# A change to a kernel

A Trainium2 kernel in raw Bass. Each change is traced through the code before it is run; then its result is given, and at the end why.

## The inputs

From the reference program:

~~~python
kernel_name = 'mk_audio_tower_d2_tok_audfeat1024_r4_da7015'
~~~

The reference program's inputs, by name, type and shape:

~~~text
x: float32 [64, 125, 256]
L0_tok_q: float32 [4, 256]
L0_tok_Wk: float32 [256, 256]
L0_tok_Wv: float32 [256, 256]
L0_attn_W_w: float32 [768, 256]
L0_attn_W_b: float32 [768]
L0_attn_proj_w: float32 [256, 256]
L0_attn_proj_b: float32 [256]
L0_attn_ln_g: float32 [256]
L0_attn_ln_b: float32 [256]
L0_attn_rpb: float32 [1023, 16]
L0_ffn_ln_gamma: float32 [256]
L0_ffn_ln_beta: float32 [256]
L0_ffn_router_w: float32 [256, 8]
L0_ffn_gate_up_w: float32 [8, 256, 2048]
L0_ffn_down_w: float32 [8, 1024, 256]
L0_ffn_shared_gate_up_w: float32 [256, 512]
L0_ffn_shared_down_w: float32 [256, 256]
L1_attn_norm_w: float32 [256]
L1_attn_v_w: float32 [256, 256]
L1_attn_v_b: float32 [256]
L1_attn_mx_w: float32 [896, 256]
L1_attn_mx_b: float32 [896]
L1_attn_h_w: float32 [256, 256]
L1_attn_h_b: float32 [256]
L1_attn_gamma: float32 [2, 128]
L1_attn_beta: float32 [2, 128]
L1_attn_alpha_rb: float32 [1, 128]
L1_attn_beta_rb: float32 [1, 128]
L1_attn_xproj_w: float32 [48, 256]
L1_attn_dt_w: float32 [256, 16]
L1_attn_dt_b: float32 [256]
L1_attn_A_log: float32 [256, 16]
L1_attn_D_p: float32 [256]
L1_ffn_ln1_g: float32 [256]
L1_ffn_ln1_b: float32 [256]
L1_ffn_ln2_g: float32 [256]
L1_ffn_ln2_b: float32 [256]
L1_ffn_w_qkv: float32 [256, 768]
L1_ffn_w_o: float32 [256, 256]
L1_ffn_w_gate: float32 [256, 8]
L1_ffn_w1: float32 [8, 256, 1024]
L1_ffn_b1: float32 [8, 1024]
L1_ffn_w2: float32 [8, 1024, 256]
L1_ffn_b2: float32 [8, 256]
~~~

## The kernel

This version passes the check below. Parts that the changes do not touch are left out, as marked.

~~~python
from contextlib import ExitStack
import numpy as np
import concourse.bass as bass
from concourse import mybir
F32 = mybir.dt.float32
U32 = mybir.dt.uint32
I32 = mybir.dt.int32
ALU = mybir.AluOpType
ACT = mybir.ActivationFunctionType
AX = mybir.AxisListType
P = 128
D = 256
KD = D // P
CLIPS, FRAMES, WIN = 64, 125, 8
S = 16
TOK = CLIPS * S
T = TOK // P
HALF = TOK // 2
HT = T // 2
POOL_HEADS = 4
H, HD = 16, 16
G = 4
E = 8
F = 1024
FB = F // P
FS = 256
Z = 128
NS = 16
DTR = 16
EPS = 1e-5
NEG = -1e30
TOP = 2
STEPS = TOP * TOK // P + E - 1
assert STEPS % 2 == 1
def layout(sizes):
    at, out = 0, {}
    for name, n in sizes:
        out[name] = (at, at + n)
        at += n
    return out, at
TOK_PACK, TOK_N = layout([("wk", KD * D), ("q", KD * POOL_HEADS), ("wv", KD * D), ("ident", P), ("tri", P), ("ones", P), ("steps", STEPS)])
L0_PACK, L0_N = layout([
    ("wq", KD * 512), ("wk", KD * 512), ("wv", KD * D), ("wo", KD * D), ("bq", G), ("bk", G),
    ("rel", H * 32), ("mask32", 32), ("ln_g", D), ("ln_b", D), ("gamma", KD), ("beta", KD),
    ("router", KD * E), ("sgu", KD * 2 * FS), ("sdn", FS // P * D), ("iota", E)])
GA_PACK, GA_N = layout([
# ... lines 47 to 49 left out
L1_PACK, L1_N = layout([
    ("wq", KD * 512), ("wk", KD * 512), ("wv", KD * D), ("wo", KD * D), ("g1", KD), ("b1", KD),
    ("g2", KD), ("b2", KD), ("router", KD * E), ("eb1", E * FB), ("eb2", D)])
ROW_PACK, ROW_N = layout([
    ("one", P), ("wv", D), ("wo", D), ("v", D), ("u", D), ("hx", D), ("h", D)])
def tower(nc, x, tok_w, l0_w, ga_w, l1_w, rows_w, moe0_gu, moe0_dn, moe1_up, moe1_dn, out, sorted_x, sorted_y):
    ctx = ExitStack()
    with ctx:
        def sb(name, cols, rows=P, dt=F32):
            return ctx.enter_context(nc.sbuf_tensor(name, [rows, cols], dt))
        def sem(name):
            return ctx.enter_context(nc.semaphore(name))
# ... lines 62 to 76 left out
        ssum = sb("ssum", 2 * H)
        tsc = sb("tsc", 2 * WIN * POOL_HEADS)
        tmx = sb("tmx", 2 * POOL_HEADS)
        tsum = sb("tsum", 2 * POOL_HEADS)
# ... lines 81 to 88 left out
        both = sb("both", T * E)
# ... lines 90 to 104 left out
        def rows3(a):
            return a[:, 0:T * D].rearrange("p (t d) -> p t d", t=T)
# ... lines 107 to 112 left out
        BUFS = (2, 3)
# ... lines 114 to 138 left out
        xwT = fm[:, 0:4096].rearrange("p (b w n) -> p b w n", b=2, w=2 * WIN)
        plT = fm[:, 4096:4608].rearrange("p (b k n) -> p b k n", b=2, k=KD)
        pooled = fm[:, 4608:5120].rearrange("p (b d) -> p b d", b=2)
        scan4 = fm[:, :].rearrange("p (a k n) -> p a k n", a=4, k=KD)
        dA, dBu, hs, hC = scan4[:, 0], scan4[:, 1], scan4[:, 2], scan4[:, 3]
# ... lines 144 to 151 left out
        xd = sb("xd", TOK, rows=48)
        def part(tensor, where, name, k=None, rows=P):
            a, b = where[name]
            ap = tensor[0:rows, a:b]
            return ap.rearrange("p (k n) -> p k n", k=k) if k else ap
        ident = part(tok_c, TOK_PACK, "ident")
        w0 = {n: part(l0_c, L0_PACK, n, k) for n, k in (
            ("wq", KD), ("wk", KD), ("wv", KD), ("wo", KD), ("bq", None), ("bk", None), ("mask32", None),
            ("ln_g", None), ("ln_b", None), ("gamma", None), ("beta", None), ("router", KD), ("sgu", KD),
            ("sdn", FS // P), ("iota", None))}
        rel = part(l0_c, L0_PACK, "rel").rearrange("p (h c) -> p h c", c=32)
        w1 = {n: part(l0_c, L1_PACK, n, k) for n, k in (
            ("wq", KD), ("wk", KD), ("wv", KD), ("wo", KD), ("g1", None), ("b1", None), ("g2", None),
            ("b2", None), ("router", KD), ("eb1", E))}
        eb2 = part(l0_c, L1_PACK, "eb2", rows=32)
# ... lines 167 to 174 left out
        ps = ctx.enter_context(nc.psum_tensor("ps", [P, 8, 512], F32))
# ... lines 176 to 180 left out
        qk_sum, qk_ready = sem("qk_sum"), sem("qk_ready")
        xw_turned, xw_copied, tok_scored, tok_shift = (sem(n) for n in ("xw_turned", "xw_copied", "tok_scored", "tok_shift"))
        tok_exp, tok_pooled, pool_turned, pool_copied = (sem(n) for n in ("tok_exp", "tok_pooled", "pool_turned", "pool_copied"))
        tok_out, h_ready, h_shifted = sem("tok_out"), sem("h_ready"), sem("h_shifted")
        var_ready, rstd_ready, normed, turned, cols_ready = (sem(n) for n in ("var_ready", "rstd_ready", "normed", "turned", "cols_ready"))
        qv_filled, qv_taken, k_filled, k_taken = (sem(n) for n in ("qv_filled", "qv_taken", "k_filled", "k_taken"))
# ... lines 187 to 215 left out
        XG_PARTS = ((0, 2), (2, 8), (8, STEPS + 1))
        NORM_SCALE = {1: (w0["gamma"], w0["beta"]), 2: (ga["norm"], None), 3: (w1["g1"], w1["b1"]), 4: (w1["g2"], w1["b2"])}
        @block.sync
        def _(sp):
            W = ((gu_w, moe0_gu), (up_w, moe1_up))
            def load_expert(n, e, b):
                sbuf, dram = W[n]
                dn = (moe0_dn, moe1_dn)[n]
                ix = bass.ds(e, 1)
                sp.dma_start(sbuf[:, b], dram[ix].rearrange("o p k f -> p (o k) f")).then_inc(expert_in[b], 16)
                sp.dma_start(dn_w[n][:, b], dn[ix].rearrange("o p f d -> p (o f) d")).then_inc(expert_in[b], 16)
            def loaded(n, b, count):
                sp.wait_ge(expert_in[b], count * 32 + (E // BUFS[0] * 32 if n and b < BUFS[0] else 0))
                sp.sem_inc(moe["expert_ready"], 1)
            def first_experts(n):
                if n == 1:
                    sp.wait_ge(moe["y_filled"], STEPS + 1)
                for b in range(BUFS[n]):
                    load_expert(n, b, b)
                for b in range(BUFS[n]):
                    loaded(n, b, 1)
# ... lines 237 to 241 left out
                def follow(e, b, count):
                    end = sp.value_load(ends[0:1, bass.ds(e, 1)], min_val=0, max_val=STEPS)
                    sp.wait_ge(moe["y_filled"], n * (STEPS + 1) + (end + 1))
                    load_expert(n, e + BUFS[n], b)
                    loaded(n, b, count)
# ... lines 247 to 259 left out
            for n in range(2):
                sp.dma_start(sorted_x[n].rearrange("(s p) d -> p s d", p=P),
                             zero[:, :].unsqueeze(1).to_broadcast([P, STEPS + 1, D])).then_inc(zeroed, 16)
            sp.wait_ge(tok_pooled, T)
            first_experts(0)
            serve_experts(0)
# ... lines 266 to 273 left out
            sp.wait_ge(out_done, 32)
        @block.tensor
        def _(pe):
            def mm(o, a, b, start, stop_, **kw):
                return nc.tensor.matmul(o, a, b, start=start, stop=stop_, **kw)
            def turn_cols(n):
                src = xh if n == 0 else ya
                for half in range(2):
                    pe.wait_ge(normed, n * T + HT * (half + 1))
                    for k in range(KD):
                        for i in range(HT):
                            last = nc.tensor.transpose(ps[:, 2 * half + k, P * i:P * i + P],
                                                       src[:, HT * half + i, P * k:P * k + P], ident)
                        last.then_inc(turned, 1)
            def project(n, w, bias):
                jd, ja = n * 16, n * 8
                for half in range(2):
# ... lines 291 to 305 left out
                    for t in range(HT * half, HT * half + HT):
                        pe.wait_ge(qv_taken, jd - 1)
                        o = ps[:, 4 + jd % 2, 0:D]
                        for k in range(KD):
                            last = mm(o, xc[:, k, P * t:P * t + P], w["wv"][:, k, :], k == 0, k == 1 and not bias)
                        if bias:
                            last = mm(o, row["one"], row["wv"], False, True)
                        last.then_inc(qv_filled, 1)
                        jd += 1
            def attend(n, w, bias):
                pe.wait_ge(qv_taken, 16 * (n + 1))
                pe.wait_ge(k_taken, 8 * (n + 1))
                b0 = n * T
                def scores(t):
                    if t >= 1:
                        pe.wait_ge(score_taken, b0 + t)
                    for m in range(G):
                        for g in range(G):
                            for j in range(G):
                                tok = slice(P * t + 32 * g, P * t + 32 * g + 32)
                                c = 32 * m
                                last = mm(ps[32 * g:32 * g + 32, j, c:c + 32], qc[32 * j:32 * j + 32, m, tok],
                                          kc[32 * j:32 * j + 32, m, tok], True, True)
                    last.then_inc(scored, 1)
                def mix(t):
                    pe.wait_ge(probs_ready, b0 + t + 1)
                    if t >= 2:
                        pe.wait_ge(mix_copied, b0 + t - 1)
                    for hh in range(H):
                        for g in range(G):
                            c = HD * hh
                            q = slice(32 * g, 32 * g + 32)
                            last = mm(ps[q, 4 + t % 2, c:c + HD], pT[q, t % 2, (hh % G) * G + hh // G, :],
                                      v[q, t, HD * hh:HD * hh + HD], True, True)
                    last.then_inc(mixed, 1)
                def turn_mix(t):
                    pe.wait_ge(mix_copied, b0 + t + 1)
                    if t >= 1:
                        pe.wait_ge(mixT_copied, b0 + t)
                    for k in range(KD):
                        last = nc.tensor.transpose(ps[:, 6, P * k:P * k + P], ya[:, t, P * k:P * k + P], ident)
                    last.then_inc(mix_turned, 1)
                def out_proj(t):
                    pe.wait_ge(mixT_copied, b0 + t + 1)
                    if t >= 1:
                        pe.wait_ge(resid_ready, b0 + t)
                    o = ps[:, 7, 0:D]
                    for k in range(KD):
                        last = mm(o, oT[:, t % 2, k, :], w["wo"][:, k, :], k == 0, k == 1 and not bias)
                    if bias:
                        last = mm(o, row["one"], row["wo"], False, True)
                    last.then_inc(projected, 1)
                for i in range(T + 4):
                    if i < T:
                        scores(i)
                    if 2 <= i <= T + 1:
                        mix(i - 2)
                    if 3 <= i <= T + 2:
                        turn_mix(i - 3)
                    if i >= 4:
                        out_proj(i - 4)
            def route(n, w):
                pe.wait_ge(cols_ready, (1, 4)[n] * 4 + 4)
                for t in range(T):
                    for k in range(KD):
                        last = mm(ps[:, 4, E * t:E * t + E], xc[:, k, P * t:P * t + P], w["router"][:, k, :], k == 0, k == 1)
                last.then_inc(routed, 1)
            def rank(n):
                pe.wait_ge(both_ready, n + 1)
                o = ps[:, 5, 0:T * E]
                for j in range(1, T):
                    mm(o[:, j * E:], ones, both[:, 0:(T - j) * E], j == 1, False, skip_group_check=True)
                mm(o, part(tok_c, TOK_PACK, "tri"), both[:, :], False, True, skip_group_check=True)
                for t in range(T):
                    last = mm(ps[:, 6, 0:E], ones, both[:, t * E:(t + 1) * E], t == 0, t == T - 1)
                last.then_inc(ranked, 1)
            def experts(n):
                w_in = (gu_w, up_w)[n]
                def turn_x(s, b):
                    pe.wait_ge(moe["xg_now_ready"], n * (STEPS + 1) + (s + 1))
                    for k in range(KD):
                        last = nc.tensor.transpose(ps[:, 6, P * k:P * k + P], xg_now[:, b, P * k:P * k + P], ident)
                    last.then_inc(moe["xg_turned"], 1)
                def hidden(s, b, first):
# ... lines 390 to 403 left out
                def turn_hidden(s, j, first):
                    pe.wait_ge(moe["hid_ready"], n * 2 * STEPS + (s * 2 + (j + 1)))
                    if not first:
                        pe.wait_ge(moe["hidT_ready"], n * 2 * STEPS + (s * 2 + (j - 1)))
                    for i in range(4):
                        last = nc.tensor.transpose(ps[:, 4 + j, P * i:P * i + P], hid[:, j, P * i:P * i + P], ident)
                    last.then_inc(moe["hid_turned"], 1)
                def down(s, b):
                    buf = pe.value_load(step_b[0:1, bass.ds(s, 1)], min_val=0, max_val=BUFS[n] - 1)
                    pe.wait_ge(moe["hidT_ready"], n * 2 * STEPS + (s * 2 + 2))
                    pe.wait_ge(moe["y_taken"], n * (STEPS + 1) + (s + 1))
                    w = dn_w[n][:, bass.ds(buf, 1)]
                    for f in range(FB):
                        last = mm(ps[:, 7, 0:D], hidT[:, b, f, :], w[:, :, f, :].rearrange("p o d -> p (o d)"), f == 0, f == FB - 1)
                    last.then_inc(moe["y_filled"], 1)
                pe.wait_ge(slots_ready, n + 1)
                pe.sem_inc(moe["y_filled"], 1)
                turn_x(0, 0)
                hidden(0, 0, True)
                turn_hidden(0, 0, True)
                turn_x(1, 1)
                turn_hidden(0, 1, True)
                with pe.Fori(0, STEPS // 2) as it:
                    for u in range(2):
                        s, b = it * 2 + (u + 1), (u + 1) % 2
                        hidden(s, b, False)
                        turn_hidden(s, 0, False)
                        turn_x(s + 1, 1 - b)
                        down(it * 2 + u, 1 - b)
                        turn_hidden(s, 1, False)
                down(STEPS - 1, (STEPS - 1) % 2)
            pe.wait_ge(w_tok, 16)
            ones = part(tok_c, TOK_PACK, "ones")
            wk = part(tok_c, TOK_PACK, "wk", KD)
            qh = part(tok_c, TOK_PACK, "q", KD)
            wv = part(tok_c, TOK_PACK, "wv", KD)
            for m in range(KD):
                for k in range(KD):
                    last = mm(ps[:, 7, POOL_HEADS * m:POOL_HEADS * m + POOL_HEADS], wk[:, k, P * m:P * m + P], qh[:, k, :], k == 0, k == 1)
            last.then_inc(qk_sum, 1)
            for i in range(T + 2):
                if i < T:
                    pe.wait_ge(x_in[i], 16)
                    for b in range(4):
                        if i >= 1:
                            pe.wait_ge(xw_copied, 4 * (i - 1) + b + 1)
                        for c in range(4):
                            w, k = 2 * b + c // 2, c % 2
                            last = nc.tensor.transpose(ps[:, b, P * c:P * c + P], frames[:, i, w, P * k:P * k + P], ident)
                        last.then_inc(xw_turned, 1)
                if i >= 2:
                    t = i - 2
                    pe.wait_ge(tok_pooled, t + 1)
                    if t >= 1:
                        pe.wait_ge(pool_copied, t)
                    for k in range(KD):
                        last = nc.tensor.transpose(ps[:, 5, P * k:P * k + P], pooled[:, t % 2, P * k:P * k + P], ident)
                    last.then_inc(pool_turned, 1)
                if i < T:
                    if i == 0:
                        pe.wait_ge(qk_ready, 1)
                    pe.wait_ge(xw_copied, 4 * (i + 1))
                    if i >= 1:
                        pe.wait_ge(tok_shift, i)
                    for w in range(WIN):
                        for k in range(KD):
                            last = mm(ps[:, 4, POOL_HEADS * w:POOL_HEADS * w + POOL_HEADS], xwT[:, i % 2, 2 * w + k, :],
                                      qk[:, POOL_HEADS * k:POOL_HEADS * k + POOL_HEADS], k == 0, k == 1)
                    last.then_inc(tok_scored, 1)
                if i >= 2:
                    t = i - 2
                    pe.wait_ge(pool_copied, t + 1)
                    if t >= 2:
                        pe.wait_ge(h_ready, t - 1)
                    for k in range(KD):
                        last = mm(ps[:, 6, D * (t % 2):D * (t % 2) + D], plT[:, t % 2, k, :], wv[:, k, :], k == 0, k == 1)
                    last.then_inc(tok_out, 1)
            pe.wait_ge(w_l0, 32)
            turn_cols(0)
            project(0, w0, True)
            attend(0, w0, True)
            turn_cols(1)
            route(0, w0)
            rank(0)
            for half in range(2):
                tok = slice(HALF * half, HALF * half + HALF)
                for fb in range(FS // P):
                    n = 2 * half + fb
                    if n >= 2:
                        pe.wait_ge(sh_hid, n - 1)
                    for part_, bank in ((0, n % 2), (1, 2 + n % 2)):
                        for k in range(KD):
                            c = FS * part_ + P * fb
                            if n < 2 and k == 0 and part_ == 0:
                                pe.wait_ge(cols_ready, 8)
                            last = mm(ps[:, bank, :], w0["sgu"][:, k, c:c + P], xc[:, k, tok], k == 0, k == 1)
                    last.then_inc(sh_filled, 1)
                for fb in range(FS // P):
                    pe.wait_ge(sh_hid, 2 * half + fb + 1)
                    if half == 0 and fb == 0:
                        pe.wait_ge(slots_ready, 1)
                    for i in range(HT):
                        o = ps[:, 4 + 2 * half + i // 2, D * (i % 2):D * (i % 2) + D]
                        last = mm(o, hid[:, fb, P * i:P * i + P], w0["sdn"][:, fb, :], fb == 0 and i % 2 == 0,
                                  fb == FS // P - 1, skip_group_check=True)
                last.then_inc(sh_down, 1)
            pe.wait_ge(sh_added, T)
            experts(0)
            turn_cols(2)
            pe.wait_ge(w_ga, 16)
            pe.wait_ge(cols_ready, 12)
# ... lines 515 to 531 left out
            def sum_states(n):
                for dk in range(KD):
                    pe.wait_ge(c_used, KD * n + dk + 1)
                    for half in range(2):
                        last = mm(ps[:, 2 * dk + half, :], ident, hC[:, dk, HALF * half:HALF * half + HALF],
                                  n == 0, n == NS - 1, skip_group_check=True)
                    last.then_inc(y_summed, 1)
            for n in range(NS):
                for r, bank, used, full in ((DTR + n, 4, b_used, b_spread), (DTR + NS + n, 6, c_used, c_spread)):
                    if n >= 1:
                        pe.wait_ge(used, KD * n)
                    for half in range(2):
                        last = mm(ps[:, bank + half, :], ident[0:48, r:r + 1].to_broadcast([48, P]),
                                  xd[:, HALF * half:HALF * half + HALF], True, True)
                    last.then_inc(full, 1)
# ... lines 547 to 574 left out
            for i in range(T + 3):
# ... lines 576 to 580 left out
                if 1 <= i <= T:
                    t = i - 1
                    pe.wait_ge(g_probs, t + 1)
                    if t >= 2:
                        pe.wait_ge(g_copied, t - 1)
                    nc.tensor.transpose(ps[:, 2 + t % 2, 0:P], gsc[:, t % 2, :], ident).then_inc(g_turned, 1)
                if 2 <= i <= T + 1:
                    t = i - 2
# ... lines 589 to 616 left out
            for t in range(T):
                bank = 4 + t // 4
                last = nc.tensor.transpose(ps[0:E, bank, P * (t % 4):P * (t % 4) + P], comb[:, E * t:E * t + E], ident)
            last.then_inc(comb_turned, 1)
            pe.wait_ge(comb_copied, 2)
# ... lines 622 to 626 left out
        def _(act):
            steps = [0]
            def link(ins):
                steps[0] += 1
                ins.then_inc(act_step, 1)
                act.wait_ge(act_step, steps[0])
            def take_cols(n):
                for half in range(2):
                    for k in range(KD):
                        act.wait_ge(turned, n * 4 + 2 * half + k + 1)
                        o = xc[:, k, HALF * half:HALF * half + HALF]
                        if n == 0:
                            a = nc.scalar.copy(o, ps[:, 2 * half + k, :])
                        else:
                            g, b = NORM_SCALE[n]
                            a = nc.scalar.activation(o, ps[:, 2 * half + k, :], ACT.Identity, scale=g[:, k:k + 1],
                                                     bias=0.0 if b is None else b[:, k:k + 1])
                        a.then_inc(cols_ready, 1)
            def attend(n, w, bias):
                b0 = n * T
                for j in range(2 * G):
                    half, m = j // G, j % G
                    act.wait_ge(k_filled, n * 8 + j + 1)
                    nc.scalar.activation(kc[:, m, HALF * half:HALF * half + HALF], ps[:, 6 + j % 2, :], ACT.Identity,
                                         bias=w["bk"][:, m:m + 1] if bias else 0.0).then_inc(k_taken, 1)
                for i in range(T + 3):
                    if i < T:
                        act.wait_ge(shifted, b0 + i + 1)
                        nc.scalar.activation(sc[:, i % 2], sc[:, i % 2], ACT.Exp).then_inc(exped, 1)
                    if 2 <= i <= T + 1:
                        t = i - 2
                        act.wait_ge(mixed, b0 + t + 1)
                        nc.scalar.copy(ya[:, t, :], ps[:, 4 + t % 2, 0:D]).then_inc(mix_copied, 1)
                    if i >= 3:
                        t = i - 3
                        act.wait_ge(mix_turned, b0 + t + 1)
                        if t >= 2:
                            act.wait_ge(projected, b0 + t - 1)
                        nc.scalar.copy(oT[:, t % 2].rearrange("p k n -> p (k n)"), ps[:, 6, 0:D]).then_inc(mixT_copied, 1)
            def route(n):
                act.wait_ge(top_diff, n + 1)
                nc.scalar.activation(wgt[:, 0:T], wgt[:, 2 * T:3 * T], ACT.Exp).then_inc(top_exp, 1)
            def experts(n):
                def take_x(s, b, first):
                    act.wait_ge(moe["xg_turned"], n * (STEPS + 1) + (s + 1))
                    if not first:
                        act.wait_ge(moe["gu_filled"], n * 2 * STEPS + (s * 2 - 2))
                    g, shift = NORM_SCALE[(1, 4)[n]]
                    for k in range(KD):
                        last = nc.scalar.activation(xgT[:, b, k, :], ps[:, 6, P * k:P * k + P], ACT.Identity,
                                                    scale=g[:, k:k + 1], bias=shift[:, k:k + 1])
                    last.then_inc(moe["xgT_ready"], 1)
                def bias_now(s, b):
                    e = act.value_load(step_e[0:1, bass.ds(s, 1)], min_val=0, max_val=E - 1)
                    nc.scalar.copy(eb_now[:, b * FB:b * FB + FB], w1["eb1"].rearrange("p e f -> p (e f)")[:, bass.ds(e * FB, FB)]).then_inc(moe["bias_now_ready"], 1)
                def act_on(s, j, first):
                    act.wait_ge(moe["clipped"], s * 2 + (j + 1))
                    if not first:
                        act.wait_ge(moe["hid_ready"], n * 2 * STEPS + (s * 2 + (j - 1)))
                    nc.scalar.activation(gact[:, j], gclip[:, j], ACT.Silu).then_inc(moe["silued"], 1)
# ... lines 687 to 697 left out
                                                    bias=eb_now[:, b * FB + 4 * j + i:b * FB + 4 * j + i + 1])
                    last.then_inc(moe["hidT_ready"], 1)
                def store(s):
                    act.wait_ge(moe["y_taken"], n * (STEPS + 1) + (s + 2))
                    act.dma_start(sorted_y[n].rearrange("(s p) d -> p s d", p=P)[:, bass.ds(s, 1), :],
                                  y_all[:, bass.ds(s, 1), :]).then_inc(moe["y_stored"], 16)
                take_x(0, 0, True)
                if n == 1:
                    bias_now(0, 0)
                for j in range(2):
                    if n == 0:
                        act_on(0, j, True)
                take_hidden(0, 0, 0, True)
                take_x(1, 1, True)
                take_hidden(0, 1, 0, True)
                with act.Fori(0, STEPS // 2) as it:
                    for u in range(2):
                        s, b = it * 2 + (u + 1), (u + 1) % 2
                        if n == 1:
                            bias_now(s, b)
                        for j in range(2):
                            if n == 0:
                                act_on(s, j, False)
                        take_hidden(s, 0, b, False)
                        take_x(s + 1, 1 - b, False)
                        take_hidden(s, 1, b, False)
                        store(it * 2 + u)
                store(STEPS - 1)
            for t in range(T + 2):
                if t < T:
                    for b in range(4):
                        act.wait_ge(xw_turned, 4 * t + b + 1)
                        if t >= 2 and b == 0:
                            act.wait_ge(tok_scored, t - 1)
                        nc.scalar.copy(xwT[:, t % 2, 4 * b:4 * b + 4].rearrange("p w n -> p (w n)"), ps[:, b, :]).then_inc(xw_copied, 1)
                if t >= 2:
                    i = t - 2
                    act.wait_ge(pool_turned, i + 1)
                    if i >= 2:
                        act.wait_ge(tok_out, i - 1)
                    nc.scalar.copy(plT[:, i % 2].rearrange("p k n -> p (k n)"), ps[:, 5, 0:D]).then_inc(pool_copied, 1)
                if t < T:
                    act.wait_ge(tok_shift, t + 1)
                    a = tsc[:, 32 * (t % 2):32 * (t % 2) + 32]
                    nc.scalar.activation(a, a, ACT.Exp, scale=1.0 / 16).then_inc(tok_exp, 1)
            take_cols(0)
            attend(0, w0, True)
            take_cols(1)
            route(0)
            for n in range(4):
                act.wait_ge(sh_clipped, n + 1)
                nc.scalar.activation(gact[:, n % 2], gclip[:, n % 2], ACT.Silu).then_inc(sh_act, 1)
            act.wait_ge(sh_hid, 4)
            experts(0)
            act.wait_ge(w_ga, 16)
            take_cols(2)
            for half in range(2):
                act.wait_ge(xd_filled, half + 1)
                nc.scalar.copy(xd[:, HALF * half:HALF * half + HALF], ps[0:48, 6 + half, :]).then_inc(xd_copied, 1)
            for j in range(4):
                act.wait_ge(dt_filled, j + 1)
                last = nc.scalar.activation(fm[:, HALF * j:HALF * j + HALF], ps[:, j, :], ACT.Abs, bias=ga["dtb"][:, j // 2:j // 2 + 1])
                last.then_inc(dt_abs, 1)
            act.wait_ge(dt_abs, 4)
            link(nc.scalar.activation(fm[:, 0:2 * TOK], fm[:, 0:2 * TOK], ACT.Exp, scale=-1.0))
            nc.scalar.activation(fm[:, 2 * TOK:4 * TOK], fm[:, 0:2 * TOK], ACT.Ln, bias=1.0).then_inc(dt_log, 1)
            nc.scalar.activation(avec[:, :], ga["A"], ACT.Exp).then_inc(a_exp, 1)
            for t in range(T):
                act.wait_ge(gv_filled, t + 1)
                nc.scalar.activation(v[:, t, :], ps[:, 4 + t % 2, 0:D], ACT.Silu).then_inc(gv_done, 1)
            act.wait_ge(a_ready, 1)
            act.wait_ge(dtu_ready, 1)
            for n in range(NS):
                for dk in range(KD):
                    if n >= 1:
                        act.wait_ge(scanned, KD * (n - 1) + dk + 1)
                    later = "p (b s) -> p b s"
                    nc.scalar.activation(dA[:, dk, :].rearrange(later, s=S)[:, :, 1:S], dt[:, dk, :].rearrange(later, s=S)[:, :, 1:S], ACT.Exp,
                                         scale=avec[:, NS * dk + n:NS * dk + n + 1]).then_inc(decay, 1)
            act.wait_ge(y_ready, 4)
            nc.scalar.activation(mxT.rearrange("p k n -> p (k n)"), ypre.rearrange("p k n -> p (k n)"), ACT.Silu).then_inc(mx_ready, 1)
# ... lines 779 to 787 left out
            for i in range(T + 3):
                if i < T:
                    act.wait_ge(g_shifted, i + 1)
                    nc.scalar.activation(gsc[:, i % 2], gsc[:, i % 2], ACT.Exp, bias=smx[:, i % 2:i % 2 + 1],
                                         accum_out=ssum[:, i % 2:i % 2 + 1]).then_inc(g_exped, 1)
                if 1 <= i <= T:
# ... lines 794 to 816 left out
            def rstd(*halves):
                ve3, rs3, half3 = (a[:, :].rearrange("p (c t) -> p c t", c=2) for a in (ve, rs, neghalf))
                for half in halves:
                    r = slice(HT * half, HT * half + HT)
                    norms[0] += 1
                    pool.wait_ge(var_ready, norms[0])
                    nc.gpsimd.tensor_tensor(rs3[:, :, r], ve3[:, :, r], half3[:, :, r], ALU.pow).then_inc(rstd_ready, 1)
            def dispatch(n):
                pool.wait_ge(zeroed, 32)
                pool.wait_ge(slots_ready, n + 1)
                for t in range(T):
                    for c in range(TOP):
                        pool.indirect_dma_start(sorted_x[n], bass.IndirectOffsetOnAxis(slot[:, c * T + t:c * T + t + 1], 0),
                                                ya[:, t, :], None).then_inc(moe["scattered"], 16)
                pool.wait_ge(moe["y_stored"], n * 16 * STEPS + (16 * STEPS))
                for t in range(T):
                    for c in range(TOP):
                        pool.indirect_dma_start(yg[:, c, t, :], None, sorted_y[n],
                                                bass.IndirectOffsetOnAxis(slot[:, c * T + t:c * T + t + 1], 0)).then_inc(gathered[t // 2], 16)
# ... lines 836 to 845 left out
        def _(dve):
            steps = [0]
            def link(ins):
                steps[0] += 1
                ins.then_inc(dve_step, 1)
                dve.wait_ge(dve_step, steps[0])
# ... lines 852 to 855 left out
            def row_stats(src, t):
                nc.vector.bn_stats(stat3[:, t, :], src[:, t, :]).then_inc(stats_done, 1)
            def rstd(half):
                r = slice(HT * half, HT * half + HT)
                norms[0] += 1
                dve.wait_ge(stats_done, HT * norms[0])
                for t in range(HT * half, HT * half + HT):
                    last = nc.vector.bn_aggr(mv3[:, t, :], stat3[:, t, :])
                link(last)
                nc.vector.tensor_scalar(ve3[:, 0, r], mv3[:, r, 1], EPS, None, ALU.add)
                nc.vector.tensor_scalar(ve3[:, 1, r], mv3[:, r, 1], 1.0 + EPS, EPS * EPS, ALU.mult, ALU.add).then_inc(var_ready, 1)
                dve.wait_ge(rstd_ready, norms[0])
            def norm_to(o, src, which, half, signal=None):
                for t in range(HT * half, HT * half + HT):
                    last = nc.vector.tensor_scalar(o[:, t, :], src[:, t, :], mv3[:, t, 0:1], rs[:, T * which + t:T * which + t + 1],
                                                   ALU.subtract, ALU.mult)
                    if signal:
                        last.then_inc(signal, 1)
            def attend(n, w, bias, finish):
                b0 = n * T
                jd = n * 16
                scale = 1.0 / 16 if bias else HD ** -0.5
                for half in range(2):
                    for m in range(G):
                        dve.wait_ge(qv_filled, jd + 1)
                        nc.vector.tensor_scalar(qc[:, m, HALF * half:HALF * half + HALF], ps[:, 4 + jd % 2, :],
                                                w["bq"][:, m:m + 1] if bias else 0.0, scale, ALU.add, ALU.mult).then_inc(qv_taken, 1)
                        jd += 1
                    for t in range(HT * half, HT * half + HT):
                        dve.wait_ge(qv_filled, jd + 1)
                        nc.vector.tensor_copy(v[:, t, :], ps[:, 4 + jd % 2, 0:D]).then_inc(qv_taken, 1)
                        jd += 1
                if bias:
                    link(nc.vector.tensor_tensor(rel, rel, mask32[:, :].unsqueeze(1).to_broadcast([P, H, 32]), ALU.add))
                for i in range(T + 5):
                    if i >= 5:
                        t = i - 5
                        dve.wait_ge(projected, b0 + t + 1)
                        nc.vector.tensor_tensor(ub[:, t, :], ps[:, 7, 0:D], xh[:, t, :], ALU.add).then_inc(resid_ready, 1)
                        dve.wait_ge(resid_ready, b0 + t + 1)
                        row_stats(ub, t)
                    if i < T:
                        t = i
                        dve.wait_ge(scored, b0 + t + 1)
                        if t >= 2:
                            dve.wait_ge(probs_ready, b0 + t - 1)
                        add = (rel.rearrange("p (j m) c -> p j m c", j=G) if bias
                               else mask32[:, :].unsqueeze(1).unsqueeze(1).to_broadcast([P, G, G, 32]))
                        nc.vector.tensor_tensor(sc[:, t % 2].rearrange("p (j m) c -> p j m c", j=G),
                                                ps[:, 0:G, 0:P].rearrange("p j (m c) -> p j m c", m=G), add, ALU.add).then_inc(score_taken, 1)
                        dve.wait_ge(score_taken, b0 + t + 1)
                        mx = smx[:, H * (t % 2):H * (t % 2) + H]
                        link(nc.vector.tensor_reduce(mx, sc[:, t % 2], AX.X, ALU.max))
                        nc.vector.tensor_tensor(sc[:, t % 2], sc[:, t % 2], mx.unsqueeze(2).to_broadcast([P, H, 32]),
                                                ALU.subtract).then_inc(shifted, 1)
                    if 1 <= i <= T:
                        t = i - 1
                        dve.wait_ge(exped, b0 + t + 1)
                        sm = ssum[:, H * (t % 2):H * (t % 2) + H]
                        link(nc.vector.tensor_reduce(sm, sc[:, t % 2], AX.X, ALU.add))
                        link(nc.vector.reciprocal(sm, sm))
                        link(nc.vector.tensor_tensor(sc[:, t % 2], sc[:, t % 2], sm.unsqueeze(2).to_broadcast([P, H, 32]), ALU.mult))
                        if t >= 2:
                            dve.wait_ge(mixed, b0 + t - 1)
                        nc.vector.transpose(pT[:, t % 2].rearrange("p h c -> p (h c)"), sc[:, t % 2].rearrange("p h c -> p (h c)")).then_inc(probs_ready, 1)
                    if i == T:
                        finish(0)
                finish(1)
# ... lines 924 to 987 left out
                def x_now(s, b):
                    nc.vector.tensor_scalar(xg_now[:, b, :], xg[:, bass.ds(s, 1), :].rearrange("p o d -> p (o d)"), 1.0, None,
                                            ALU.mult).then_inc(moe["xg_now_ready"], 1)
# ... lines 991 to 1003 left out
                def take_y(s):
                    dve.wait_ge(moe["y_filled"], n * (STEPS + 1) + (s + 2))
                    nc.vector.tensor_scalar(y_all[:, bass.ds(s, 1), :].rearrange("p o d -> p (o d)"), ps[:, 7, 0:D], 1.0, None,
                                            ALU.mult).then_inc(moe["y_taken"], 1)
# ... lines 1008 to 1015 left out
                with dve.Fori(0, STEPS // 2) as it:
                    for u in range(2):
                        s, b = it * 2 + (u + 1), (u + 1) % 2
                        dve.wait_ge(moe["xg_turned"], n * (STEPS + 1) + (s))
                        x_now(s + 1, 1 - b)
                        elementwise(s, 0, False)
                        elementwise(s, 1, False)
                        take_y(it * 2 + u)
                take_y(STEPS - 1)
                w3 = wgt[:, :].rearrange("p (c t) -> p c t", c=3)
                for t in range(T):
                    if t % 2 == 0:
                        dve.wait_ge(gathered[t // 2], 16 * 2 * TOP * (n + 1))
                    for c in range(TOP):
                        if c:
                            dve.wait_ge(moe["added"], n * TOP * T + (TOP * t + c))
                        nc.vector.scalar_tensor_tensor(h[:, t, :], yg[:, c, t, :], w3[:, 1 + c, t:t + 1], h[:, t, :],
                                                       ALU.mult, ALU.add).then_inc(moe["added"], 1)
                    if finish:
                        dve.wait_ge(moe["added"], n * TOP * T + TOP * (t + 1))
                        row_stats(h, t)
                        if t % HT == HT - 1:
                            finish(t // HT)
            ones = part(tok_c, TOK_PACK, "ones")
            dve.wait_ge(qk_sum, 1)
            nc.vector.tensor_copy(qk[:, :], ps[:, 7, 0:KD * POOL_HEADS]).then_inc(qk_ready, 1)
            for i in range(T + 2):
                if i < T:
                    t = i
                    a = tsc[:, 32 * (t % 2):32 * (t % 2) + 32].rearrange("p (w h) -> p w h", w=WIN)
                    s = ps[:, 4, 0:32].rearrange("p (w h) -> p w h", w=WIN)
                    mx = tmx[:, 4 * (t % 2):4 * (t % 2) + 4]
                    dve.wait_ge(tok_scored, t + 1)
                    link(nc.vector.tensor_reduce(mx, s.rearrange("p w h -> p h w"), AX.X, ALU.max))
                    nc.vector.tensor_tensor(a, s, mx.unsqueeze(1).to_broadcast([P, WIN, POOL_HEADS]), ALU.subtract).then_inc(tok_shift, 1)
                if i >= 2:
                    t = i - 2
                    dve.wait_ge(tok_out, t + 1)
                    nc.vector.tensor_copy(h[:, t, :], ps[:, 6, D * (t % 2):D * (t % 2) + D]).then_inc(h_ready, 1)
                if 1 <= i <= T:
                    t = i - 1
                    a = tsc[:, 32 * (t % 2):32 * (t % 2) + 32].rearrange("p (w h) -> p w h", w=WIN)
                    sm = tsum[:, 4 * (t % 2):4 * (t % 2) + 4]
                    wb = wbar[:, WIN * (t % 2):WIN * (t % 2) + WIN]
                    dve.wait_ge(tok_exp, t + 1)
                    link(nc.vector.tensor_reduce(sm, a.rearrange("p w h -> p h w"), AX.X, ALU.add))
                    link(nc.vector.reciprocal(sm, sm))
                    link(nc.vector.scalar_tensor_tensor(a, a, 1.0 / POOL_HEADS, sm.unsqueeze(1).to_broadcast([P, WIN, POOL_HEADS]),
                                                        ALU.mult, ALU.mult))
                    link(nc.vector.tensor_reduce(wb, a, AX.X, ALU.add))
                    dve.wait_ge(x_in[t], 16)
                    if t >= 2:
                        dve.wait_ge(pool_turned, t - 1)
                    o = pooled[:, t % 2, :]
                    link(nc.vector.tensor_scalar(o, frames[:, t, 0, :], wb[:, 0:1], None, ALU.mult))
                    for w in range(1, WIN):
                        last = nc.vector.scalar_tensor_tensor(o, frames[:, t, w, :], wb[:, w:w + 1], o, ALU.mult, ALU.add)
                        if w < WIN - 1:
                            link(last)
                    last.then_inc(tok_pooled, 1)
                if i >= 2:
                    dve.wait_ge(h_ready, i - 1)
                    row_stats(h, i - 2)
                    if i - 2 == HT:
                        rstd(0)
                        norm_to(xh, h, 0, 0, normed)
            rstd(1)
            norm_to(xh, h, 0, 1, normed)
            dve.wait_ge(w_l0, 32)
            nc.vector.tensor_copy(mask32[:, :], w0["mask32"])
            link(nc.vector.tensor_copy(iota[:, :], w0["iota"]))
            def finish_0(half):
                mine = range(HT * half, HT * half + HT)
                rstd(half)
                for t in mine:
                    last = nc.vector.scalar_tensor_tensor(ub[:, t, :], ub[:, t, :], mv3[:, t, 0:1], w0["ln_g"], ALU.subtract, ALU.mult)
                link(last)
                for t in mine:
                    if t == 0:
                        dve.wait_ge(h_shifted, T)
                    nc.vector.scalar_tensor_tensor(h[:, t, :], ub[:, t, :], rs[:, t:t + 1], h[:, t, :], ALU.mult, ALU.add).then_inc(h_ready, 1)
                for t in mine:
                    dve.wait_ge(h_ready, T + t + 1)
                    row_stats(h, t)
                rstd(half)
                norm_to(ya, h, 1, half, normed)
            attend(0, w0, True, finish_0)
            route(0)
            def gate_times_up(n, filled, clip_, acted, ready):
                def clip():
                    nc.vector.tensor_scalar(gclip[:, n % 2], ps[:, n % 2, :], -10.0, 10.0, ALU.max, ALU.min).then_inc(clip_, 1)
                def mult():
                    nc.vector.tensor_tensor(hid[:, n % 2], gact[:, n % 2], ps[:, 2 + n % 2, :], ALU.mult).then_inc(ready, 1)
                return clip, mult
            for n in range(4):
                clip, mult = gate_times_up(n, sh_filled, sh_clipped, sh_act, sh_hid)
                dve.wait_ge(sh_filled, n + 1)
# ... lines 1113 to 1121 left out
            def finish_experts(half):
                rstd(half)
                norm_to(ya, h, 1, half, normed)
                norm_to(xh, h, 0, half)
# ... lines 1126 to 1163 left out
                nc.vector.scalar_tensor_tensor(ypre[:, dk, tok], xc[:, dk, tok], ga["D"][:, dk:dk + 1], ps[:, j, :],
                                               ALU.mult, ALU.add).then_inc(y_ready, 1)
# ... lines 1166 to 1202 left out
            def finish_1(half):
                rstd(half)
                norm_to(ya, ub, 0, half, normed)
                for t in range(HT * half, HT * half + HT):
                    nc.vector.tensor_tensor(h[:, t, :], h[:, t, :], ub[:, t, :], ALU.add).then_inc(h_ready, 1)
            attend(1, w1, False, finish_1)
            dve.wait_ge(h_ready, 3 * T)
            route(1)
            dve.wait_ge(comb_turned, 1)
# ... lines 1212 to 1218 left out
def kernel(**inp):
# ... lines 1220 to 1223 left out
    def blocks(w):
        k, n = w.shape
        return w.reshape(k // P, P, n).transpose(1, 0, 2).reshape(P, -1)
    def per_feature(b):
        return b.reshape(-1, P).T
    def everywhere(b):
        return np.broadcast_to(b, (P, b.shape[-1]))
    def padded_heads(w):
        w = w.reshape(w.shape[0], H, HD)
        out = np.zeros((w.shape[0], H, 32), f32)
        out[:, :, :HD] = w
        return out.reshape(w.shape[0], H * 32)
    def on_rows(w, rows=P):
        out = np.zeros((rows, w.shape[1]), f32)
        out[:w.shape[0]] = w
        return out
    def pack(parts, where, n, rows=P):
        out = np.zeros((rows, n), f32)
        for name, (s, e) in where.items():
            out[:, s:e] = parts[name]
        return out
    x = np.zeros((CLIPS, P, D), f32)
    x[:, :FRAMES] = a["x"]
    x = x.reshape(T, P, WIN * D)
    tok_w = pack({"wk": blocks(a["L0_tok_Wk"]), "q": blocks(a["L0_tok_q"].T), "wv": blocks(a["L0_tok_Wv"].T),
                  "ident": np.eye(P, dtype=f32), "tri": np.triu(np.ones((P, P), f32), 1), "ones": np.ones((P, P), f32),
                  "steps": everywhere(np.arange(STEPS, dtype=f32))}, TOK_PACK, TOK_N)
    tok = np.arange(P)
# ... lines 1252 to 1265 left out
    l0_w = pack({
        "wq": blocks(padded_heads(w[0:D].T)), "wk": blocks(padded_heads(w[D:2 * D].T)), "wv": blocks(w[2 * D:].T),
        "wo": blocks(a["L0_attn_proj_w"].T), "bq": per_feature(padded_heads(bq[None])[0]),
        "bk": per_feature(padded_heads(bk[None])[0]), "rel": rel, "mask32": mask32,
# ... lines 1270 to 1276 left out
    ga_w = pack({
# ... lines 1278 to 1282 left out
        "bes": be[swap][:, None], "mask": mask128}, GA_PACK, GA_N)
    wq, wk, wv = np.split(a["L1_ffn_w_qkv"], 3, axis=1)
    l1_w = pack({
        "wq": blocks(padded_heads(wq)), "wk": blocks(padded_heads(wk)), "wv": blocks(wv), "wo": blocks(a["L1_ffn_w_o"]),
        "g1": per_feature(a["L1_ffn_ln1_g"]), "b1": per_feature(a["L1_ffn_ln1_b"]),
        "g2": per_feature(a["L1_ffn_ln2_g"]), "b2": per_feature(a["L1_ffn_ln2_b"]), "router": blocks(a["L1_ffn_w_gate"]),
# ... lines 1289 to 1292 left out
    rows_w = pack({
        "one": first, "wv": on_rows(bv[None], 32), "wo": on_rows(a["L0_attn_proj_b"][None], 32),
        "v": on_rows(a["L1_attn_v_b"][None], 32), "u": on_rows(mx_b[None, 0:D], 32),
        "hx": on_rows(mx_b[None, 640:896], 32), "h": on_rows(a["L1_attn_h_b"][None], 32)}, ROW_PACK, ROW_N, 32)
    def expert_blocks(w3):
        e, k, n = w3.shape
        return np.ascontiguousarray(w3.reshape(e, k // P, P, n).transpose(0, 2, 1, 3))
# ... lines 1300 to 1304 left out
    args = [nc.dram_tensor(n, v_.shape, F32, kind="ExternalInput").ap() for n, v_ in arrays.items()]
    out = nc.dram_tensor("out", (TOK, D), F32, kind="ExternalOutput").ap()
    scratch = [[nc.dram_tensor(f"{n}{i}", (rows, D), F32, kind="Internal").ap() for i in range(2)]
# ... lines 1308 to 1312 left out
~~~

## The check

Each version is built for the chip and then run in the instruction-level simulator with its race detector on. The run must end, and the outputs must be finite and agree with the reference within bounds. A version can fail by a data race, a semaphore race, a deadlock, NaN or inf, wrong values, a read of memory that it has not written, or a refusal by the build. The simulator fills memory that was never written with NaN and refuses most reads of bytes that still belong to an earlier tile.

## Change 1, to the kernel above

~~~diff
--- before.py
+++ after.py
@@ -451,14 +451,6 @@
                             w, k = 2 * b + c // 2, c % 2
                             last = nc.tensor.transpose(ps[:, b, P * c:P * c + P], frames[:, i, w, P * k:P * k + P], ident)
                         last.then_inc(xw_turned, 1)
-                if i >= 2:
-                    t = i - 2
-                    pe.wait_ge(tok_pooled, t + 1)
-                    if t >= 1:
-                        pe.wait_ge(pool_copied, t)
-                    for k in range(KD):
-                        last = nc.tensor.transpose(ps[:, 5, P * k:P * k + P], pooled[:, t % 2, P * k:P * k + P], ident)
-                    last.then_inc(pool_turned, 1)
                 if i < T:
                     if i == 0:
                         pe.wait_ge(qk_ready, 1)
@@ -472,6 +464,12 @@
                     last.then_inc(tok_scored, 1)
                 if i >= 2:
                     t = i - 2
+                    pe.wait_ge(tok_pooled, t + 1)
+                    if t >= 1:
+                        pe.wait_ge(pool_copied, t)
+                    for k in range(KD):
+                        last = nc.tensor.transpose(ps[:, 5, P * k:P * k + P], pooled[:, t % 2, P * k:P * k + P], ident)
+                    last.then_inc(pool_turned, 1)
                     pe.wait_ge(pool_copied, t + 1)
                     if t >= 2:
                         pe.wait_ge(h_ready, t - 1)
@@ -730,16 +728,16 @@
                         if t >= 2 and b == 0:
                             act.wait_ge(tok_scored, t - 1)
                         nc.scalar.copy(xwT[:, t % 2, 4 * b:4 * b + 4].rearrange("p w n -> p (w n)"), ps[:, b, :]).then_inc(xw_copied, 1)
+                if t < T:
+                    act.wait_ge(tok_shift, t + 1)
+                    a = tsc[:, 32 * (t % 2):32 * (t % 2) + 32]
+                    nc.scalar.activation(a, a, ACT.Exp, scale=1.0 / 16).then_inc(tok_exp, 1)
                 if t >= 2:
                     i = t - 2
                     act.wait_ge(pool_turned, i + 1)
                     if i >= 2:
                         act.wait_ge(tok_out, i - 1)
                     nc.scalar.copy(plT[:, i % 2].rearrange("p k n -> p (k n)"), ps[:, 5, 0:D]).then_inc(pool_copied, 1)
-                if t < T:
-                    act.wait_ge(tok_shift, t + 1)
-                    a = tsc[:, 32 * (t % 2):32 * (t % 2) + 32]
-                    nc.scalar.activation(a, a, ACT.Exp, scale=1.0 / 16).then_inc(tok_exp, 1)
             take_cols(0)
             attend(0, w0, True)
             take_cols(1)
@@ -1048,10 +1046,6 @@
                     dve.wait_ge(tok_scored, t + 1)
                     link(nc.vector.tensor_reduce(mx, s.rearrange("p w h -> p h w"), AX.X, ALU.max))
                     nc.vector.tensor_tensor(a, s, mx.unsqueeze(1).to_broadcast([P, WIN, POOL_HEADS]), ALU.subtract).then_inc(tok_shift, 1)
-                if i >= 2:
-                    t = i - 2
-                    dve.wait_ge(tok_out, t + 1)
-                    nc.vector.tensor_copy(h[:, t, :], ps[:, 6, D * (t % 2):D * (t % 2) + D]).then_inc(h_ready, 1)
                 if 1 <= i <= T:
                     t = i - 1
                     a = tsc[:, 32 * (t % 2):32 * (t % 2) + 32].rearrange("p (w h) -> p w h", w=WIN)
@@ -1074,6 +1068,9 @@
                             link(last)
                     last.then_inc(tok_pooled, 1)
                 if i >= 2:
+                    t = i - 2
+                    dve.wait_ge(tok_out, t + 1)
+                    nc.vector.tensor_copy(h[:, t, :], ps[:, 6, D * (t % 2):D * (t % 2) + D]).then_inc(h_ready, 1)
                     dve.wait_ge(h_ready, i - 1)
                     row_stats(h, i - 2)
                     if i - 2 == HT:
~~~

### Trace

1. The hunks in order:
 - PE, first hunk: the pooled transpose block (`tok_pooled`, `pool_copied`, bank 5, `pool_turned`) leaves its place before the scores.
 - PE, second hunk: the block returns after `tok_scored`, directly before the `plT` matmuls into bank 6.
 - ACT: the `tsc` Exp (`tok_shift`, `tok_exp`) moves before the bank 5 copy to `plT`.
 - DVE, two hunks: the `h` copy out of bank 6 (`tok_out`, `h_ready`) moves from before pooling to after it.
 No size, shape or new name. T = 64*16/128 = 8.

2. Does a wait cycle appear? At i=0, PE turns the frames, ACT copies, PE scores, DVE shifts (`tok_shift` 1), ACT exponentiates. At i=2, PE scores tile 2 after `tok_shift` 2, then waits `tok_pooled` 1, which DVE raises in trip 1 from `tok_exp` 1. ACT in trip 2 waits `tok_shift` 3, needing `tok_scored` 3, already issued before PE's new wait. Then `pool_turned` 1 and `pool_copied` 1 follow. This closes.

3. Middle trip 5: PE scores tile 5 (`tok_shift` 5), turns pooled tile 3 (`tok_pooled` 4, from DVE trip 4), waits `pool_copied` 4 and `h_ready` 2. DVE trip 5 shifts tile 5, pools tile 4 (`tok_exp` 5, `pool_turned` 3 from PE trip 4), then waits `tok_out` 4 from PE trip 5. None of PE's waits there needs DVE's later work. Trips 8 and 9 drop the scores; PE needs `tok_pooled` 7, then 8, both raised before the moved copies. No deadlock.

4. SBUF reuse. `pooled[:, t % 2, :]` is rewritten after `pool_turned` t-1, hence after tile t-2 was transposed. `plT` is rewritten after `tok_out` i-1, hence after its old matmuls. `tsc` for tile t is rewritten by DVE after its own reductions of tile t-2. `row_stats` still follows `dve.wait_ge(h_ready, i - 1)`, matched by the copy just before it. Each closes on its quoted wait. Operands keep their engines and memories.

5. Banks 4 and 5. Scores still wait `tok_shift` i, so the previous DVE reads of bank 4 are done. The transpose into bank 5 waits `pool_copied` t, so ACT's previous read is done. Both are exclusive by whole bank.

6. Bank 6 holds two tiles: `ps[:, 6, D * (t % 2):...]`. PE writes tile t after `h_ready` t-1, which proves only that tile t-2 was copied. May DVE still be reading tile t-1 from the other half? The Trainium skill says that PE writing and VectorE reading the same bank and quadrant collide even at disjoint columns. All four quadrants are used here.

7. Before the change, DVE trip t+1 copied `h` of tile t-1 and then pooled tile t. PE's `tok_pooled` t+1 therefore came from DVE work behind that copy, in a strict FIFO queue. That order is now reversed: `tok_pooled` t+1 rises first, the copy comes later.

8. Does another chain restore it? `pool_copied` t+1 comes from ACT trip t+2, where Exp now precedes the copy and waits `tok_shift` t+3. DVE raises that in trip t+2, after copying tile t-1 in trip t+1. So for t+2 < 8, that is t up to 5, bank 6 is ordered. The ACT hunk closes these trips.

9. The tail, PE trip 8, t=6: ACT has no Exp. PE waits `tok_pooled` 7, `pool_copied` 6 and 7, and `h_ready` 5. DVE trip 7 pools tile 6, raises `tok_pooled` 7, then copies tile 5 from columns 256 to 511 of bank 6, raising `h_ready` 6. `pool_copied` 7 needs `pool_turned` 7 and `tok_out` 5 only. PE then writes columns 0 to 255 of bank 6. Nothing makes this write follow the copy of tile 5.

10. PE trip 9, t=7 repeats it: `tok_pooled` 8 precedes DVE's copy of tile 6 in trip 8, and `h_ready` 6 proves only tile 5. PE writes columns 256 to 511 while the read of columns 0 to 255 may be in flight. By time, the DVE copy starts right after pooling while PE still needs two transposes and an ACT copy, so actual overlap is uncertain; order is still missing.

11. Later use of bank 6: `turn_cols(0)` waits `normed` up to 8, behind the last `h` copy, so the attention phase starts clean.

12. Weighing: no cycle, no stale SBUF read, no value change. The one fault is the unordered bank 6 pair at t=6 and t=7, first met at t=6. Byte ranges are disjoint, so a checker that looks only at bytes or at true overlap could miss it. The forecast is a data race by PSUM bank conflict, with moderate confidence.

Verdict before the run: it fails with a data race (chance of passing: 40 in 100).

### Result

The version failed with a data race.

~~~text
PsumBankConflict: PSUM bank conflict (core 0): PE WRITE(ps) and the earlier DVE READ(ps) both use PSUM bank 6, partitions 0-31, and nothing orders them: the earlier instruction is DVE instruction #122 and engine PE is only synchronized with DVE instructions through #121.
Prior Instruction I-5939 : DVE TensorCopy wait:S[tok_out]>=6 out=[dt.float32@h_rows_set+1280:[[2048, 128], [1, 256]]] in=[dt.float32@ps_set+3328:[[4096, 128], [1, 256]]]  update:S[h_ready]++1
Current Instruction I-632 :  PE Matmult wait:S[h_ready]>=5 out=[dt.float32@ps_set+3072:[[4096, 128], [1, 256]]] in=[dt.float32@tok_c_set+520:[[1439, 128], [1, 256]], dt.float32@fm_set+4096:[[8192, 128], [1, 128]]] start_tensor_calc=True stop_tensor_calc=False tile_size=(128, 128) tile_position=(0, 0) 
~~~

## Trying a fix

Step 9 found this fault. DVE #122, waiting `tok_out` 6 and raising `h_ready`, is the copy of tile 5; the PE Matmult with `h_ready>=5` writes tile 6 into bank 6. Its wait must count tile t-1's copy: `h_ready` t, from t=1.

~~~diff
--- before.py
+++ after.py
@@ -472,6 +472,6 @@
                     last.then_inc(pool_turned, 1)
                     pe.wait_ge(pool_copied, t + 1)
-                    if t >= 2:
-                        pe.wait_ge(h_ready, t - 1)
+                    if t >= 1:
+                        pe.wait_ge(h_ready, t)
                     for k in range(KD):
                         last = mm(ps[:, 6, D * (t % 2):D * (t % 2) + D], plT[:, t % 2, k, :], wv[:, k, :], k == 0, k == 1)
~~~

Every bank 6 write now follows DVE's read of the tile before it, including t=6 and t=7. No cycle appears: DVE raises `h_ready` t in trip t+1 from `tok_out` t, which PE signals before its own trip t+2. The next increment needs `tok_out` t+1, hence comes after the wait. The moved Exp and pooling keep their waits. The remaining risk is a left-out line that relied on the old order. Chance of passing: 92 in 100.

The patched version passed the check.

The pass confirms that `h_ready` t gives the checker its missing order; the patched version was not run on a chip. It cures the fault and keeps every move of the change. For t up to 5 the order already held, so it adds order only at t=6 and t=7. "Its wait must count" is too strong: DVE's copy put back ahead of pooling would also order it, but takes back the change's DVE move.

## Why change 1 failed

The rule, which the Trainium skill states and the message applies, is that two engines need ordering per bank and quadrant, disjoint columns included. In the passing kernel the copy stood ahead of pooling in DVE's strict FIFO, so `tok_pooled` covered it, in the draining trips too. On a chip an actual overlap raises `PSUM_COLLISION` and can corrupt data; whether these two would overlap in time is not run.

The trace in hindsight. The forecast of a data race was right. Step 9 decided it, and step 8 correctly explains why t up to 5 is ordered through ACT's Exp. The result settles the doubt in step 12: the checker objects to missing order on one bank and quadrant and does not require shared bytes. The doubt in step 10, whether the two overlap in time, stays open. Step 10's second pair, t=7 against the copy of tile 6, was not reported on its own; in the patched version `h_ready` 7 orders it.

To carry over. When one engine's PSUM access moves behind the increment that another engine waits on, recheck every access of that other engine to the same bank and quadrant, the draining trips included, where a third engine's step that supplied the order may be skipped.
